# A change to a kernel

A Trainium2 kernel in raw Bass. Each change is traced through the code before it is run; then its result is given, and at the end why.

## The inputs

From the reference program:

~~~python
kernel_name = 'mk_xattn_ffn_d4_seqx_r8_1718f1'
~~~

The reference program's inputs, by name, type and shape:

~~~text
x: float32 [16, 128, 128]
ctx_1024: float32 [16, 128, 128]
L0_xattn_Wq: float32 [128, 128]
L0_xattn_Wkv: float32 [128, 256]
L0_xattn_Wproj: float32 [128, 128]
L0_xattn_q_gamma: float32 [8]
L0_xattn_k_gamma: float32 [8]
L0_ffn_weight: float32 [128, 128]
L0_ffn_ln_gamma: float32 [128]
L0_ffn_ln_beta: float32 [128]
L1_xattn_Wq: float32 [128, 8]
L1_xattn_bq: float32 [8]
L1_xattn_Wout: float32 [128, 128]
L1_xattn_bout: float32 [128]
L1_ffn_cn_w1: float32 [128, 128]
L1_ffn_cn_b1: float32 [128]
L1_ffn_cn_w2: float32 [128, 64]
L1_ffn_cn_b2: float32 [64]
L1_ffn_cn_w3: float32 [64, 32]
L1_ffn_cn_b3: float32 [32]
L1_ffn_cn_w4: float32 [32, 1]
L1_ffn_cn_b4: float32 [1]
L1_ffn_gc_w1: float32 [128, 64]
L1_ffn_gc_b1: float32 [64]
L1_ffn_gc_w2: float32 [64, 32]
L1_ffn_gc_b2: float32 [32]
L1_ffn_gc_w3: float32 [32, 1]
L1_ffn_gc_b3: float32 [1]
L1_ffn_adaptive_range: float32 [1]
L2_xattn_Wq: float32 [128, 128]
L2_xattn_bq: float32 [128]
L2_xattn_Wk: float32 [128, 128]
L2_xattn_bk: float32 [128]
L2_xattn_Wv: float32 [128, 128]
L2_xattn_bv: float32 [128]
L2_xattn_Wo: float32 [128, 128]
L2_xattn_bo: float32 [128]
L2_ffn_w1s: float32 [128, 512]
L2_ffn_w2s: float32 [128, 512]
L2_ffn_w3s: float32 [512, 128]
L2_ffn_W1: float32 [8, 128, 512]
L2_ffn_W2: float32 [8, 128, 512]
L2_ffn_W3: float32 [8, 512, 128]
L2_ffn_Wg: float32 [128, 8]
L3_xattn_Wq: float32 [128, 128]
L3_xattn_bq: float32 [128]
L3_xattn_Wk: float32 [128, 128]
L3_xattn_bk: float32 [128]
L3_xattn_Wv: float32 [128, 128]
L3_xattn_bv: float32 [128]
L3_xattn_Wo: float32 [128, 128]
L3_xattn_bo: float32 [128]
L3_ffn_w1: float32 [512, 128]
L3_ffn_b1: float32 [512]
L3_ffn_w2: float32 [128, 512]
L3_ffn_b2: float32 [128]
~~~

## The kernel

This version passes the check below. Parts that the changes do not touch are left out, as marked.

~~~python
from contextlib import ExitStack
import numpy as np
import concourse.bass as bass
from concourse import mybir
ALU = mybir.AluOpType
ACT = mybir.ActivationFunctionType
AX = mybir.AxisListType
F32 = mybir.dt.float32
BF16 = mybir.dt.bfloat16
I32 = mybir.dt.int32
U32 = mybir.dt.uint32
P = 128
B = 16
H, HD = 16, 8
CB = 4
NC = B // CB
CW = CB * P
# ... lines 18 to 23 left out
FK = FF // P
NX = B + NE - 1
NT = B + NX
T1 = B // 2
# ... lines 28 to 34 stand in the diff
def past(n):
    return n + 1 + LEAD
def past_dma(n, dmas=1):
    return 16 * dmas * (n + 1 + LEAD)
class Chain:
    def __init__(self, eng, sem):
        self.eng, self.sem, self.done = eng, sem, 0
        self.it, self.per, self.at = None, 0, 0
    def step(self, ins):
        ins.then_inc(self.sem, 1)
        self.at += 1
        self.eng.wait_ge(self.sem, self.count())
# ... lines 47 to 57 left out
def make_constants():
    c = {}
    eye = np.eye(P, dtype=np.float32)
    p = np.arange(P)
    c["ident"] = eye
    half, d, place = p // 64, (p % 64) // 8, p % 8
# ... lines 64 to 71 stand in the diff
        for pair in range(2):
            for part in range(2):
                selr[64 * h + 2 * pair + part, pair, :] = 1.0
    c["selr"] = selr.reshape(P, 2 * P)
# ... lines 76 to 80 left out
    for to, fr, s in ((0, 2, 1), (1, 3, -1), (2, 0, -1), (3, 1, 1)):
# ... lines 82 to 84 left out
    c["before"] = (p[:, None] < p[None, :]).astype(np.float32)
    c["first"] = np.broadcast_to(NE - np.arange(NE, dtype=np.float32), (P, NE))
    c["tile_rows"] = np.broadcast_to(P * np.arange(B, dtype=np.float32), (P, B))
    c["tile_no"] = np.broadcast_to(np.arange(NX, dtype=np.float32), (P, NX))
# ... lines 89 to 95 stand in the diff
ST_FFN0, ST_CORR, ST_TWIST, ST_MOE, ST_BIT = 1, 2, 3, 5, 7
K_TOP = int(2 * np.log(256))
# ... lines 98 to 108 left out
def build_program(nc, I, out):
    with ExitStack() as ctx:
        def sb(name, shape, dt=F32):
            return ctx.enter_context(nc.sbuf_tensor(name, shape, dt))
        def sem(name):
            return ctx.enter_context(nc.semaphore(name))
# ... lines 115 to 119 left out
        bank = [t[:, u, :] for t in (score_ps, *prob_ps, chain_ps) for u in range(2)]
        x_sb = sb("x_sb", [P, B, P])
        cst = sb("cst", [P, sum(CWIDTH)])
        C = {}
# ... lines 124 to 127 left out
        ident = C["ident"]
# ... lines 129 to 137 left out
        xT = sb("xT", [P, 2, CW])
        ctx_in = sb("ctx_in", [P, 2, CB, P])
        wraw = sb("wraw", [P, 12, P])
        wq = sb("wq", [P, 3, P])
        wk = sb("wk", [P, 3, P])
        wvo3 = sb("wvo3", [P, 2, P])
        colraw = sb("colraw", [P, 8])
# ... lines 145 to 151 stand in the diff
        negm = sb("negm", [P, 2, 2, 8])
        mpad = sb("mpad", [P, 2, GH, P], BF16)
        maxrows = sb("maxrows", [P, GH * P], BF16)
        selb = sb("selb", [P, 2, P], BF16)
        probs = sb("probs", [P, 2, 2 * GH * P])
# ... lines 157 to 162 stand in the diff
        rs1 = sb("rs1", [P, B])
        lnrow = sb("lnrow", [P, 2, P])
# ... lines 165 to 168 left out
        ones_sq = sb("ones_sq", [P, P])
        mean_sq = sb("mean_sq", [P, P])
        w_c = sb("w_c", [P, HD])
        bq_c = sb("bq_c", [P, HD])
# ... lines 173 to 175 left out
        k1 = sb("k1", [P, P])
# ... lines 177 to 192 left out
        rn = tws
        bvb = mm2
# ... lines 195 to 205 left out
        ctxT = spare_slot(4).rearrange("p (c n) -> p c n", c=NC)
# ... lines 207 to 215 left out
        xs = sb("xs", [P, 2, P])
# ... lines 217 to 237 left out
        qk_dram = [dram(f"qk_parts{l}", [2, NC, 2, 3, P // 2, CW], BF16) for l in range(3)]
        v_dram = [dram(f"v_rows{l}", [NC, P, CB * (H // 2) * VW]) for l in range(3)]
        s_cst, s_cst2 = sem("s_cst"), sem("s_cst2")
        s_x = [sem(f"s_x{c}") for c in range(NC)]
# ... lines 242 to 248 stand in the diff
            s = sem(name)
            s_lead.append((s, per))
# ... lines 251 to 257 stand in the diff
        s_vb = [item(f"s_vb{l}") for l in range(3)]
        s_vst = [item(f"s_vst{u}", 16) for u in range(4)]
        s_stk = [sem(f"s_stk{c}") for c in range(NC)]
        s_stk0 = [sem(f"s_stk_first{c}") for c in range(NC)]
        s_sc, s_max, s_mparts, s_mtp, s_mt = item("s_sc"), item("s_max"), item("s_mparts"), item("s_mtp"), item("s_mt")
        s_xb, s_pad = sem("s_xb"), sem("s_pad")
        s_mhi, s_rden = item("s_mhi"), item("s_rden")
        s_oc, s_or = item("s_oc"), item("s_or")
        s_st, s_exp, s_av, s_norm = item("s_st"), item("s_exp"), item("s_av"), item("s_norm")
        s_atp, s_atc, s_y, s_xup = item("s_atp"), item("s_atc"), item("s_y"), item("s_xup")
        s_done = sem("s_done")
        s_out = sem("s_out")
        s_rp = item("s_rp")
        s_k1p, s_k1 = item("s_k1p"), item("s_k1")
        s_pe1, s_dve1, s_act1 = sem("s_pe1"), sem("s_dve1"), sem("s_act1")
        s_skew = sem("s_skew")
        s_w5e = sem("s_w5e")
        s_w5, s_w7, s_zero = sem("s_w5"), sem("s_w7"), sem("s_zero")
        s_rows, s_scat = sem("s_rows"), sem("s_scat")
        s_gath = [sem(f"s_gath{c}") for c in range(NC)]
# ... lines 278 to 284 left out
        s_bclip = sem("s_bit_clip")
        s_w1 = sem("s_w1")
        s_c1, s_g1, s_c2, s_g2, s_c3, s_g3, s_c4, s_g4, s_cyc, s_twp, s_tws = (
            item(f"s_tw_{k}") for k in ("p1", "g1", "p2", "g2", "p3", "g3", "p4", "g4", "cyc", "twp", "tws"))
        s_dve = sem("s_dve")
        s_sp = sem("s_sp")
        block = ctx.enter_context(nc.Block())
        loads0, loads = [], []
        xcols = xall[:].rearrange("p b t -> p (b t)")
        CN = {1: w_cn[:, 0:P], 2: w_cn[:, P:P + 64], 3: w_cn[0:64, P + 64:P + 96], 4: w_cn[0:32, P + 96:2 * P + 96]}
        GC = {1: w_gc[:, 0:64], 2: w_gc[0:64, 64:96], 3: w_gc[0:32, 96:96 + P]}
        def col(name):
            return I[name].rearrange("(p a) -> p a", a=1)
        def row(name):
            return I[name].rearrange("(a n) -> a n", a=1)
        wsrc = [I["L0_xattn_Wq"], I["L0_xattn_Wkv"][:, 0:P], I["L0_xattn_Wkv"][:, P:2 * P], I["L0_xattn_Wproj"]]
        for l in (1, 2):
# ... lines 302 to 308 stand in the diff
                      (colraw[:, 5 + l:6 + l], col(f"{ATT[l]}_bv")),
                      (borow[:, l, :], row(f"{ATT[l]}_bo").broadcast_to([P, P]))]
        loads += [(w_c[:], I["L1_xattn_Wq"]), (bq_c[:], row("L1_xattn_bq").broadcast_to([P, HD]))]
        loads_mid = [(w_f0[:], I["L0_ffn_weight"]),
              (lnrow[:, 0, :], row("L0_ffn_ln_gamma").broadcast_to([P, P])),
              (lnrow[:, 1, :], row("L0_ffn_ln_beta").broadcast_to([P, P])),
              (wout_c[:], I["L1_xattn_Wout"]), (bout_c[:], row("L1_xattn_bout").broadcast_to([P, P]))]
        loads1 = [(CN[1], I["L1_ffn_cn_w1"]), (CN[2], I["L1_ffn_cn_w2"]), (CN[3], I["L1_ffn_cn_w3"]),
# ... lines 317 to 334 left out
        loads7 = [(wb[:, 0, :].rearrange("p (k d) -> p k d", k=FK), w3rows(I["L3_ffn_w1"])), (wb[:, 1, :], I["L3_ffn_w2"]),
                  (b1row[:], row("L3_ffn_b1").broadcast_to([P, FF])), (b2row[:], row("L3_ffn_b2").broadcast_to([P, P]))]
        def wv(l):
            return wraw[:, 4 * l + 2, :] if l < 2 else wvo3[:, 0, :]
        def wo(l):
            return wraw[:, 4 * l + 3, :] if l < 2 else wvo3[:, 1, :]
        RMS_JOBS = 2 * NC
        K_JOBS = 2 * NC
        def job_late(c, l):
            return RMS_JOBS + 2 * c + l - 1
        def qjob(l, c):
            return RMS_JOBS + K_JOBS + (l - 1) * NC + c
        def vjob(l, c):
            return c if l == 0 else NC + 2 * c + l - 1
        def tjob(st, c):
            return 2 * c + 1 if st == 0 else NC * (1 + st) + c
        def proj(n):
            return bank[4 + n % 2][:]
# ... lines 353 to 377 stand in the diff
            for half in range(2):
                sp.dma_start(dst[half].rearrange("s p n -> p s n"), parts[64 * half:64 * half + 64, u]).then_inc(s_stored[u], 16)
        def of_rms(m):
# ... lines 381 to 405 stand in the diff
            act.activation(ms[:, m % 2, :], ms[:, m % 2, :], ACT.Sqrt, bias=eps6[:, 0:1]).then_inc(s_root, 1)
        def dve_meansq(dve, m):
            dve.wait_ge(s_sq, past(m))
            dve.tensor_reduce(ms[:, m % 2, :], sq[:].rearrange("p (g l d) -> p (g l) d", g=8, d=HD), AX.X, ALU.add).then_inc(s_ms, 1)
        def dve_normed(dve, ch, m):
            inv = ms[:, m % 2, :]
# ... lines 412 to 418 stand in the diff
            pe.wait_ge(s_ctx[c % 2], 16 * (c // 2 + 1))
            pe.wait_ge(s_xT, past(2 * c - 2))
            for k in range(CB):
                mm = pe.transpose(bank[0][:, k * P:(k + 1) * P], ctx_in[:, c % 2, k, :], ident)
            mm.then_inc(s_tr, 1)
        def pe_x_columns(pe, c):
            pe.wait_ge(s_xn, past(c))
            pe.wait_ge(s_xT, past(2 * c - 1))
            for k in range(CB):
                mm = pe.transpose(bank[1][:, k * P:(k + 1) * P], xn[:, c % 2, k, :], ident)
            mm.then_inc(s_tr, 1)
        def act_prep_columns(act, t):
            c = t // 2
            act.wait_ge(s_tr, past(t))
# ... lines 433 to 465 stand in the diff
            sp.dma_start(v_dram[l][c], v_out[:, v % 4].rearrange("p a w -> p (a w)")).then_inc(s_vst[v % 4], 16)
        def values_stored(sp, v):
            sp.wait_ge(s_vst[v % 4], past_dma(v // 4))
        STK_DMAS = 13
        def sp_load(sp, l, c, w, sem=None):
            slot = (q_slot, k_slot)[w][c]
            for half in range(2):
                for turn, s0 in enumerate(((0, 1, 0), (0, 0, 1))[w]):
                    r0 = 64 * half + 16 * turn
                    sp.dma_start(slot[r0:r0 + 16].rearrange("p h b t -> p (h b t)"),
                                 qk_dram[l][w, c, half, s0:s0 + 2].rearrange("s (d h) n -> (s d) (h n)", h=8)
                                 ).then_inc(sem or s_stk[c], 16)
        def sp_load_values(sp, l, c):
            sp.dma_start(v_in[:, c % 2].rearrange("p a w -> p (a w)"), v_dram[l][c]).then_inc(s_stk[c], 16)
# ... lines 480 to 523 left out
        def pe_values(pe, l, b, pair):
            n = B * l + b
            pe.wait_ge(s_exp, past(2 * n + pair))
            if pair == 0:
                pe.wait_ge(s_xup, past(upd(ST_ATT[l], max(b - 2, -1))))
# ... lines 529 to 534 left out
            mm.then_inc(s_av, 1)
        def pe_rows_of_heads(pe, l, b):
            n = B * l + b
            pe.wait_ge(s_oc, past(n))
            for g in range(2):
                mm = pe.transpose(chain_of(n)[:, (2 + g) * P:(3 + g) * P], o_sb[:, n % 2, g * P:(g + 1) * P], ident)
            mm.then_inc(s_or, 1)
        def pe_attT(pe, l, b):
            n = B * l + b
            pe.wait_ge(s_norm, past(n))
# ... lines 545 to 550 stand in the diff
            n = B * l + b
# ... lines 552 to 559 left out
        def dve_maxlo(dve, l, b):
            n = B * l + b
            dve.wait_ge(s_mhi, past(n))
            dve.tensor_tensor(max_parts(n, 1), negm[:, n % 2].rearrange("p a (f j) -> p a f j", f=2), max_parts(n, 0),
                              ALU.subtract).then_inc(s_mparts, 1)
# ... lines 565 to 568 left out
        def dve_recip(dve, l, b):
            n = B * l + b
            dve.wait_ge(s_or, past(n))
            dve.reciprocal(rden[:].rearrange("p (l f) -> p l f", f=2), heads_ps(n)[:, :, :, HD]).then_inc(s_rden, 1)
# ... lines 573 to 600 left out
        def act_heads(act, l, b):
            n = B * l + b
            act.wait_ge(s_av, past(2 * n + 1))
            act.wait_ge(s_or, past(n - 2))
            act.activation(o_sb[:, n % 2, :], chain_of(n)[:, 0:2 * P], ACT.Copy).then_inc(s_oc, 1)
        def act_attT(act, l, b):
# ... lines 607 to 609 left out
            act.activation(attT[:, n % 2, :], chain_of(n)[:, 0:P], ACT.Copy).then_inc(s_atc, 1)
        def act_maxima(act, l, b):
# ... lines 612 to 614 left out
            act.activation(maxrows[:], prob_ps[0][:, 0, 0:GH * P // 2].bitcast(BF16), ACT.Copy).then_inc(s_mt, 1)
        def act_exp(act, l, b, pair):
            n = B * l + b
            act.wait_ge(s_st, past(2 * (2 * n + pair) + 1))
            act.wait_ge(s_av, past(2 * (n - 1) + pair))
            act.activation(probs[:, pair, :], prob_ps[pair][:].rearrange("p f n -> p (f n)"), ACT.Exp,
                           scale=float(1 / np.sqrt(HD))).then_inc(s_exp, 1)
# ... lines 622 to 649 stand in the diff
                stored(sp, qjob(l, c))
                sp_load(sp, l, c, 0)
        def batches(i):
            return [i + k if 0 <= i + k < B else None for k in (-2, -1, 0, 1)]
# ... lines 654 to 666 stand in the diff
                if one is not None:
# ... lines 668 to 686 left out
        def attention_dve(dve, ch, l):
# ... lines 688 to 695 stand in the diff
                if ahead is not None:
# ... lines 697 to 722 left out
        def attention_sp(sp, l):
            def left(c):
                sp.wait_ge(s_av, past(2 * (B * l + c * CB + CB - 1) + 1))
# ... lines 726 to 738 stand in the diff
            cs = slice(c * CB, (c + 1) * CB)
# ... lines 740 to 746 left out
        def dve_rows(dve, st, c):
            u = c % 2
            rstd_ready(dve, norm(st), c)
            dve.wait_ge(s_tr, past(tjob(st, c - 2) if st == 0 else tjob(st, c) - 2))
# ... lines 751 to 755 left out
        def pe_columns(pe, t, u, src):
            pe.wait_ge(s_xn, past(t - NC))
            pe.wait_ge(s_xT, past(t - 2))
# ... lines 759 to 761 left out
        def act_columns(act, t, u):
            act.wait_ge(s_tr, past(t))
            act.activation(xT[:, u, :], bank[u][:], ACT.Copy).then_inc(s_xT, 1)
# ... lines 765 to 773 left out
        def dve_update_chunk(dve, ch, st, c, rp, scale=None):
# ... lines 775 to 782 left out
            ins.then_inc(s_xup, CB)
            dve.wait_ge(s_xup, past(upd(st, c * CB + CB - 1)))
# ... lines 785 to 787 left out
        def over(row, n):
            return row.unsqueeze(1).broadcast_to([P, n, row.shape[1]])
        def ffn0_dve(dve, ch):
            st = ST_FFN0
            dve.wait_ge(s_wmid, 16 * len(loads_mid))
# ... lines 793 to 798 left out
            for c in range(NC):
# ... lines 800 to 802 left out
                for k in range(CB):
                    b = c * CB + k
                    ins = dve.tensor_scalar(xall[:, b, :], x_sb[:, b, :], mv[:, b, 0:1], rs1[:, b:b + 1],
                                            ALU.subtract, ALU.mult)
                ch.step(ins)
                xc = xall[:, c * CB:(c + 1) * CB, :]
# ... lines 809 to 814 stand in the diff
            beta, gain, lo = sc[:, 3:4], sc[:, 4:5], sc[:, 5:6]
# ... lines 816 to 822 left out
            gam, to_q, to_y = sc[:, 6:7], sc[:, 7:8], sc[:, 8:9]
# ... lines 824 to 828 left out
            dve.drain().then_inc(s_dve1, 1)
            lim = float(np.float32(128.0 - 1e-5))
            def rows(c):
                dve.wait_ge(s_tr, past(tjob(st, c) - 2))
# ... lines 833 to 836 left out
                rows(c)
# ... lines 838 to 843 stand in the diff
            pe.wait_ge(s_dve1, DVE1["amax_col"])
            pe.transpose(bank[6][0:1, 0:P], sc[:, 1:2], ident).then_inc(s_pe1, 1)
# ... lines 846 to 849 left out
            for c in range(NC):
                if c + 1 < NC:
                    pe_columns(pe, tjob(ST_FFN0, c + 1), (c + 1) % 2, xn)
                pe.wait_ge(s_xup, bank_used(ST_FFN0, c))
# ... lines 854 to 858 left out
        def corr_dve(dve, ch):
# ... lines 860 to 871 left out
            ch.step(dve.drain())
# ... lines 873 to 1197 left out
            def step(j, u, turn, up, down, e=None, ahead=False):
                if up is not None:
                    pe_up(pe, j + 1, 1 - u, up, e)
                if turn is not None:
                    pe_tileT(pe, j + 2, u, turn)
                if down is not None:
                    pe_down(pe, j - 1, 1 - u, down)
                e = expert(pe, j + 2) if ahead else None
                pe_gT(pe, j, u)
                return e
# ... lines 1208 to 1347 left out
        def bit_dve(dve, ch):
# ... lines 1349 to 1379 left out
            def bias(c, k):
# ... lines 1381 to 1474 left out
        def bit_act(act):
# ... lines 1476 to 1491 left out
            for c in range(NC + 1):
                if c < NC:
                    act.wait_ge(s_tr, past(tjob(st, c)))
                    act.activation(xqT[:, c % 2, :], bank[c % 2][:, 0:CW // 2].bitcast(BF16), ACT.Copy).then_inc(s_xT, 1)
# ... lines 1496 to 1502 left out
        def bit_pool(pool):
            for c in range(NC):
                q = bq[:, c % 3]
                if c == 0:
                    pool.tensor_tensor(xall[:], x_sb[:], over(b2row[:], B), ALU.add).then_inc(s_xb, 1)
# ... lines 1508 to 1516 left out
        def _(sp):
# ... lines 1518 to 1520 left out
            for t, s in loads0[0::2]:
                sp.dma_start(t, s).then_inc(s_w0, 16)
            context(sp, 1)
# ... lines 1524 to 1531 stand in the diff
                    context(sp, c + 2)
                sp_store(sp, 2 * c, qk_dram[0][1, c])
                sp_values(sp, 0, c)
                sp_store(sp, 2 * c + 1, qk_dram[0][0, c])
# ... lines 1536 to 1558 stand in the diff
            queries_sp(sp, 2)
# ... lines 1560 to 1565 left out
            sp.wait_ge(s_w1, 16 * len(loads1))
            sp.wait_ge(s_w5, 16 * len(loads5))
            sp.wait_ge(s_w5e, 16 * len(loads5e))
            sp.wait_ge(s_w7, 16 * len(loads7))
            sp.wait_ge(s_out, 16 * NC)
        @block.gpsimd
        def _(pool):
# ... lines 1573 to 1578 left out
            pool.memset(v_out.rearrange("p u a (f w) -> p u a f w", f=3)[:, :, :, 0:3:2, HD:HD + 1], 1.0).then_inc(s_early, 1)
            for c in range(NC):
                pool_rstd_chunk(pool, 0, c)
            pool.memset(ones_row[:], 1.0).then_inc(s_const, 1)
            pool.memset(ones_sq[:], 1.0).then_inc(s_const, 1)
# ... lines 1584 to 1590 stand in the diff
                    sp_load(pool, 0, c, w, s_stk0[c])
            after_att = [norm(st) + 1 for st in ST_ATT]
            for n in range(norm(ST_BIT) + 2):
# ... lines 1594 to 1596 left out
                for l in range(3):
                    if n == norm(ST_ATT[l]):
                        if l > 0:
                            pool.wait_ge(s_xn, past(tjob(ST_ATT[l], NC - 1) - NC))
                            pool.wait_ge(s_bor, 1)
                            pool.tensor_tensor(x_sb[:], x_sb[:], over(borow[:, l, :], B), ALU.add).then_inc(s_xb, 1)
                        attention_pool(pool, l)
                        if l == 0:
                            pool.dma_start(rows_dram[T1:T2].rearrange("n t d -> t n d"), over(skew[:], NX)).then_inc(s_zero, 16)
# ... lines 1606 to 1609 left out
        def _(act):
            x_chunk(act, 0)
            for t, s in loads0[1::2]:
                act.dma_start(t, s).then_inc(s_w0, 16)
# ... lines 1614 to 1643 stand in the diff
            queries_act(act, 1)
# ... lines 1645 to 1647 left out
            attention_act(act, 2)
            bit_act(act)
# ... lines 1650 to 1716 stand in the diff
            dve.wait_ge(s_w1, 16 * len(loads1))
# ... lines 1718 to 1725 left out
            dve.drain().then_inc(s_done, 1)
        @block.tensor
# ... lines 1728 to 1769 stand in the diff
            pe.wait_ge(s_w1, 16 * len(loads1))
# ... lines 1771 to 1793 left out
~~~

## The check

Each version is built for the chip and then run in the instruction-level simulator with its race detector on. The run must end, and the outputs must be finite and agree with the reference within bounds. A version can fail by a data race, a semaphore race, a deadlock, NaN or inf, wrong values, a read of memory that it has not written, or a refusal by the build. The simulator fills memory that was never written with NaN and refuses most reads of bytes that still belong to an earlier tile. The race detector takes semaphore waits and drains, with what follows from them, as order. Queue order serves between TensorE's matmuls and transposes, except in the row-tile case below; on another engine it does not order a compute instruction's write after an earlier compute instruction's read, whatever the distance. It also counts as data races, when nothing orders them, two engines on one PSUM bank and 32-partition quadrant, reads included; two matmuls from different row tiles of one tiling mode into one bank and quadrant; and two Pool instructions in which different Q7 cores both read or both write the same 16 partitions, the cores being counted from each operand's start partition. A wait on an engine's compute instruction covers its earlier compute instructions. Most reads of SBUF or PSUM bytes last written under another tensor's name are refused, padding included.

## Change 1, to the kernel above

~~~diff
--- before.py
+++ after.py
@@ -28,7 +28,7 @@
 T2 = T1 + NX
 EPS = 1e-5
 NS = 4
-NP = 3
+NP = 4
 LEAD = 16
 def upd(st, b):
     return B * st + b
@@ -64,8 +64,6 @@
     head = 2 * place + half
     perm = np.zeros((P, P), np.float32)
     perm[head * HD + d, p] = 1.0
-    c["spread_d"] = np.zeros((P, P), np.float32)
-    c["spread_d"][d, p] = 1.0
     c["perm"] = perm
     selr = np.zeros((P, 2, P), np.float32)
     for h in range(2):
@@ -89,7 +87,7 @@
     return c
 CONSTS = make_constants()
 CORDER = list(CONSTS)
-CEARLY = 2
+CEARLY = 1
 CWIDTH = [CONSTS[k].shape[1] for k in CORDER]
 ATT = {0: "L0_xattn", 1: "L2_xattn", 2: "L3_xattn"}
 ST_ATT = (0, 4, 6)
@@ -145,7 +143,6 @@
         colbias = sb("colbias", [P, 8])
         borow = sb("borow", [P, 3, P])
         sq = sb("sq", [P, CW])
-        resid = sb("resid", [P, 2, CW])
         parts = sb("parts", [P, NP, 3, CW], BF16)
         k_own = sb("k_own", [P, 2, 8, CB, P], BF16)
         v_in = sb("v_in", [P, 2, CB * H // 2, VW])
@@ -157,6 +154,9 @@
         o_sb = sq[:].rearrange("p (u n) -> p u n", u=2)
         rden = sb("rden", [P, H])
         ms = sb("ms", [P, 2, CB * H])
+        negid = sb("negid", [P, P], BF16)
+        gam = sb("gam", [P, 2, HD])
+        wkg = sb("wkg", [P, P])
         att = sb("att", [P, 2, P])
         attT = sb("attT", [P, 2, P])
         xall = sb("xall", [P, B, P])
@@ -242,7 +242,7 @@
         s_w0, s_w, s_wmid = sem("s_w0"), sem("s_w"), sem("s_wmid")
         s_ctx = [sem("s_ctx_even"), sem("s_ctx_odd")]
         s_early, s_const = sem("s_early"), sem("s_const")
-        s_wt0, s_wprep0 = sem("s_wt0"), sem("s_wprep0")
+        s_wprep0 = sem("s_wprep0")
         s_wt, s_wprep = sem("s_wt"), sem("s_wprep")
         s_lead = []
         def item(name, per=1):
@@ -251,7 +251,7 @@
             return s
         s_var, s_rstd = item("s_var"), item("s_rstd")
         s_xn, s_tr, s_xT = item("s_xn"), item("s_tr"), item("s_xT")
-        s_proj, s_hi, s_r1, s_mid, s_lo = item("s_proj"), item("s_hi"), item("s_r1"), item("s_mid"), item("s_lo")
+        s_proj, s_hi, s_r1, s_mid, s_r2, s_lo = (item(f"s_{k}") for k in ("proj", "hi", "r1", "mid", "r2", "lo"))
         s_rr, s_sq, s_ms, s_root, s_rms = item("s_rr"), item("s_sq"), item("s_ms"), item("s_root"), item("s_rms")
         s_stored = [item(f"s_stored{k}", 32) for k in range(NP)]
         s_vp, s_bor, s_borp = item("s_vp"), sem("s_bor"), sem("s_borp")
@@ -302,7 +302,7 @@
             wsrc += [I[f"{ATT[l]}_{w}"] for w in ("Wq", "Wk", "Wv", "Wo")]
         for i, s in enumerate(wsrc):
             (loads0 if i < 3 else loads).append((wraw[:, i, :], s))
-        loads0 += [(colraw[0:HD, 0:1], col("L0_xattn_q_gamma")), (colraw[0:HD, 1:2], col("L0_xattn_k_gamma"))]
+        loads0 += [(gam[:, k, :], row(f"L0_xattn_{w}_gamma").broadcast_to([P, HD])) for k, w in enumerate("qk")]
         for l in (1, 2):
             loads += [(colraw[:, 2 * l:2 * l + 1], col(f"{ATT[l]}_bq")),
                       (colraw[:, 2 * l + 1:2 * l + 2], col(f"{ATT[l]}_bk")),
@@ -353,25 +353,27 @@
         def stored(eng, n):
             eng.wait_ge(s_stored[n % NP], past_dma(n // NP, 2))
         def pe_project(pe, n, w, xs):
-            pe.wait_ge(s_r1, past(n - 2))
+            pe.wait_ge(s_lo, past(n - 2))
             pe.matmul(proj(n), w, xs, start=True, stop=True).then_inc(s_proj, 1)
-        def act_hi(act, n, bias=0.0, scale=1.0):
+        def pe_less_hi(pe, n):
+            pe.wait_ge(s_hi, past(n))
+            pe.matmul(proj(n), negid[:], parts[:, n % NP, 1, :], start=False, stop=True, skip_group_check=True).then_inc(s_r1, 1)
+        def pe_less_mid(pe, n):
+            pe.wait_ge(s_mid, past(n))
+            pe.matmul(proj(n), negid[:], parts[:, n % NP, 0, :], start=False, stop=True, skip_group_check=True).then_inc(s_r2, 1)
+        def act_hi(act, n, bias=0.0):
             act.wait_ge(s_proj, past(n))
             stored(act, n - NP)
-            act.activation(parts[:, n % NP, 1, :], proj(n), ACT.Identity, bias=bias, scale=scale).then_inc(s_hi, 1)
-        def act_mid(act, n):
+            act.activation(parts[:, n % NP, 1, :], proj(n), ACT.Identity, bias=bias).then_inc(s_hi, 1)
+        def act_mid(act, n, bias=0.0):
             act.wait_ge(s_r1, past(n))
-            act.activation(parts[:, n % NP, 0, :], resid[:, n % 2, :], ACT.Identity).then_inc(s_mid, 1)
-        def dve_r1(dve, n, op, scalar):
-            r, hi = resid[:, n % 2, :], parts[:, n % NP, 1, :]
-            dve.wait_ge(s_lo, past(n - 2))
-            dve.wait_ge(s_hi, past(n))
-            dve.scalar_tensor_tensor(out=r, in0=proj(n), scalar=scalar, in1=hi,
-                                     op0=op, op1=ALU.subtract).then_inc(s_r1, 1)
-        def dve_lo(dve, n):
-            dve.wait_ge(s_mid, past(n))
-            dve.tensor_tensor(parts[:, n % NP, 2, :], resid[:, n % 2, :], parts[:, n % NP, 0, :],
-                              ALU.subtract).then_inc(s_lo, 1)
+            act.activation(parts[:, n % NP, 0, :], proj(n), ACT.Identity, bias=bias).then_inc(s_mid, 1)
+        def dve_mid(dve, n, bias=0.0):
+            dve.wait_ge(s_r1, past(n))
+            dve.tensor_scalar(parts[:, n % NP, 0, :], proj(n), bias, None, ALU.add).then_inc(s_mid, 1)
+        def act_lo(act, n, bias=0.0):
+            act.wait_ge(s_r2, past(n))
+            act.activation(parts[:, n % NP, 2, :], proj(n), ACT.Identity, bias=bias).then_inc(s_lo, 1)
         def sp_store(sp, n, dst):
             u = n % NP
             sp.wait_ge(s_lo, past(n))
@@ -381,25 +383,31 @@
             return m // 2, m % 2 == 0
         def grouped(t):
             return t.rearrange("p (g d l) -> p g d l", g=8, d=HD)
+        def square_ps(m):
+            return bank[6 if m % 2 == 0 else 3]
+        def normed_ps(m):
+            return bank[2 + m % 2]
         def pe_rms_rows(pe, m):
             c, is_k = of_rms(m)
             xs = ctxT[:, c, :] if is_k else xT[:, c % 2, :]
             pe.wait_ge(s_xT, past(m))
+            pe.wait_ge(s_sq, past(m - 2))
             pe.wait_ge(s_rms, past(m - 2))
-            for k in range(CB):
-                mm = pe.matmul(bank[2 + m % 2][:, k * P:(k + 1) * P], xs[:, k * P:(k + 1) * P],
-                               (wk if is_k else wq)[:, 0, :], start=True, stop=True)
+            for ps, w in ((square_ps(m), wk[:, 0, :]), (normed_ps(m), wkg[:])) if is_k else ((normed_ps(m), wq[:, 0, :]),):
+                for k in range(CB):
+                    mm = pe.matmul(ps[:, k * P:(k + 1) * P], xs[:, k * P:(k + 1) * P], w, start=True, stop=True)
             mm.then_inc(s_rr, 1)
         def pe_rms_columns(pe, m):
             pe.wait_ge(s_rms, past(m))
-            pe.wait_ge(s_r1, past(m - 2))
+            pe.wait_ge(s_lo, past(m - 2))
             for k in range(CB):
-                mm = pe.transpose(proj(m)[:, k * P:(k + 1) * P], rn[:, m % 2, k * P:(k + 1) * P], ident)
+                mm = pe.matmul(proj(m)[:, k * P:(k + 1) * P], rn[:, m % 2, k * P:(k + 1) * P], ident,
+                               start=k == 0, stop=k == CB - 1)
             mm.then_inc(s_proj, 1)
         def act_square(act, m):
             act.wait_ge(s_rr, past(m))
             act.wait_ge(s_ms, past(m - 1))
-            act.activation(sq[:].rearrange("p (g l d) -> p g d l", g=8, d=HD), grouped(bank[2 + m % 2][:]), ACT.Square,
+            act.activation(sq[:].rearrange("p (g l d) -> p g d l", g=8, d=HD), grouped(square_ps(m)[:]), ACT.Square,
                            scale=float(1 / np.sqrt(HD))).then_inc(s_sq, 1)
         def act_root(act, m):
             act.wait_ge(s_ms, past(m))
@@ -412,7 +420,7 @@
             dve.wait_ge(s_root, past(m))
             ch.step(dve.reciprocal(inv, inv))
             dve.wait_ge(s_proj, past(m - 2))
-            dve.tensor_tensor(grouped(rn[:, m % 2, :]), grouped(bank[2 + m % 2][:]),
+            dve.tensor_tensor(grouped(rn[:, m % 2, :]), grouped(normed_ps(m)[:]),
                               inv.rearrange("p (g l) -> p g l", g=8).unsqueeze(2).broadcast_to([P, 8, HD, 8]),
                               ALU.mult).then_inc(s_rms, 1)
         def pe_ctx_columns(pe, c):
@@ -433,33 +441,25 @@
             if t % 2 == 1:
                 act.wait_ge(s_rr, past(t - 4))
             act.activation(ctxT[:, c, :] if t % 2 == 0 else xT[:, c % 2, :], bank[t % 2][:], ACT.Copy).then_inc(s_xT, 1)
+        def value_ps(l):
+            return bank[6 if l == 1 else 7]
         def pe_values_rows(pe, l, c):
-            v = vjob(l, c)
-            if l == 0:
-                pe.wait_ge(s_vb[0], past(c - 2))
-            elif c > 0:
-                pe.wait_ge(s_vb[l], past(c - 1))
+            pe.wait_ge(s_vb[l], past(c - 1))
             for k in range(CB):
-                mm = pe.matmul(bank[6 + v % 2][:, k * P:(k + 1) * P], ctxT[:, c, k * P:(k + 1) * P], wv(l),
+                mm = pe.matmul(value_ps(l)[:, k * P:(k + 1) * P], ctxT[:, c, k * P:(k + 1) * P], wv(l),
                                start=True, stop=True)
             mm.then_inc(s_vp, 1)
-        def value_slots(v):
+        def value_slots(l, v):
             o = v_out[:, v % 4].rearrange("p a (h w) -> p a h w", h=3)[:, :, 0:3:2, 0:HD]
-            return o, bank[6 + v % 2][:].rearrange("p (a h d) -> p a h d", h=2, d=HD)
+            return o, value_ps(l)[:].rearrange("p (a h d) -> p a h d", h=2, d=HD)
         def value_slot_free(eng, v):
             eng.wait_ge(s_vst[v % 4], past_dma(v // 4 - 1))
         def act_values(act, l, c):
             v = vjob(l, c)
             act.wait_ge(s_vp, past(v))
             value_slot_free(act, v)
-            o, i = value_slots(v)
+            o, i = value_slots(l, v)
             act.activation(o, i, ACT.Copy).then_inc(s_vb[l], 1)
-        def dve_values(dve, l, c):
-            v = vjob(l, c)
-            dve.wait_ge(s_vp, past(v))
-            value_slot_free(dve, v)
-            o, i = value_slots(v)
-            dve.tensor_copy(o, i).then_inc(s_vb[l], 1)
         def sp_values(sp, l, c):
             v = vjob(l, c)
             sp.wait_ge(s_vb[l], past(c))
@@ -545,6 +545,8 @@
             pe.transpose(chain_of(n)[:, 0:P], att[:, n % 2, :], ident).then_inc(s_atp, 1)
         def pe_outproj(pe, l, b):
             n = B * l + b
+            if n == 0:
+                pe.wait_ge(s_w, 16 * len(loads))
             pe.wait_ge(s_atc, past(n))
             pe.matmul(chain_of(n)[:, P:2 * P], attT[:, n % 2, :], wo(l), start=True, stop=True).then_inc(s_y, 1)
         def dve_max(dve, l, b, pair):
@@ -622,28 +624,101 @@
         def queries_pe(pe, l):
             pe_columns(pe, tjob(ST_ATT[l], 0), 0, xn)
             for c in range(NC):
+                pe.wait_ge(s_xT, past(tjob(ST_ATT[l], c)))
+                pe_project(pe, qjob(l, c), wq[:, l, :], xT[:, c % 2, :])
+                pe_less_hi(pe, qjob(l, c))
                 if c + 1 < NC:
                     pe_columns(pe, tjob(ST_ATT[l], c + 1), (c + 1) % 2, xn)
-                pe.wait_ge(s_xT, past(tjob(ST_ATT[l], c)))
-                pe_project(pe, qjob(l, c), wq[:, l, :], xT[:, c % 2, :])
+                pe_less_mid(pe, qjob(l, c))
         def queries_act(act, l):
             bias = colbias[:, 2 * l:2 * l + 1]
             act_columns(act, tjob(ST_ATT[l], 0), 0)
             for c in range(NC):
+                act_hi(act, qjob(l, c), bias)
                 if c + 1 < NC:
-                    if c > 0:
-                        act.wait_ge(s_proj, past(qjob(l, c - 1)))
                     act_columns(act, tjob(ST_ATT[l], c + 1), (c + 1) % 2)
-                act_hi(act, qjob(l, c), bias=bias)
-                act_mid(act, qjob(l, c))
+                act_lo(act, qjob(l, c), bias)
         def queries_dve(dve, l):
             bias = colbias[:, 2 * l:2 * l + 1]
             dve_rows(dve, ST_ATT[l], 0)
             for c in range(NC):
                 if c + 1 < NC:
                     dve_rows(dve, ST_ATT[l], c + 1)
-                dve_r1(dve, qjob(l, c), ALU.add, bias)
-                dve_lo(dve, qjob(l, c))
+                dve_mid(dve, qjob(l, c), bias)
+        def permuted(t):
+            return t.rearrange("p (l f d) -> p f d l", f=2, d=HD)
+        def by_half(t):
+            return t.rearrange("p (f d l) -> p f d l", f=2, d=HD)
+        def late_pe(pe):
+            pe.wait_ge(s_w, 16 * len(loads))
+            pe.wait_ge(s_xup, past(upd(ST_ATT[0], B - 1)))
+            for k in range(4):
+                pe.transpose(bank[6][:, k * P:(k + 1) * P], wraw[:, 8 + k, :], ident)
+            pe.matmul(bank[7][:, 2:6], C["perm"], colraw[:, 2:6], start=True, stop=True).then_inc(s_wt, 1)
+            for b in range(B):
+                mm = pe.matmul(bank[3][:, b * HD:(b + 1) * HD], ctxT[:, b // CB, (b % CB) * P:(b % CB + 1) * P], w_c[:],
+                               start=True, stop=True)
+            mm.then_inc(s_k1p, 1)
+            pe.wait_ge(s_wprep, 1)
+            for l in (1, 2):
+                mm = pe.matmul(bank[2][:, (l - 1) * P:l * P], bvb[:, l - 1, :], wo(l), start=True, stop=True)
+            mm.then_inc(s_borp, 1)
+            for j in range(K_JOBS + 1):
+                n, c, l = RMS_JOBS + j, j // 2, 1 + j % 2
+                if j < K_JOBS:
+                    pe_project(pe, n, wk[:, l, :], ctxT[:, c, :])
+                if j > 0:
+                    pe_less_mid(pe, n - 1)
+                if j < K_JOBS:
+                    pe_values_rows(pe, l, c)
+                    pe_less_hi(pe, n)
+            pe.wait_ge(s_lo, past(RMS_JOBS + K_JOBS - 1))
+            for l in (1, 2):
+                pe.wait_ge(s_vb[l], past(NC - 1))
+            pe.wait_ge(s_k1, past(0))
+            pe.wait_ge(s_bor, 1)
+        def late_act(act):
+            act.wait_ge(s_w, 16 * len(loads))
+            act.wait_ge(s_const, 6)
+            for w, k in ((wq, 0), (wk, 1)):
+                act.activation(by_half(w[:, 1, :]), permuted(wraw[:, 4 + k, :]), ACT.Copy)
+            for l in (1, 2):
+                act.activation(bvb[:, l - 1, :], ones_sq[:], ACT.Copy, scale=colraw[:, 5 + l:6 + l])
+            act.wait_ge(s_wt, 1)
+            for w, k in ((wq, 0), (wk, 1)):
+                act.activation(by_half(w[:, 2, :]), permuted(bank[6][:, k * P:(k + 1) * P]), ACT.Copy)
+            act.activation(wvo3[:].rearrange("p k n -> p (k n)"), bank[6][:, 2 * P:4 * P], ACT.Copy)
+            act.activation(colbias[:, 2:6], bank[7][:, 2:6], ACT.Copy)
+            act.drain().then_inc(s_wprep, 1)
+            act.wait_ge(s_wprep, 1)
+            def kb(j):
+                l = 1 + j % 2
+                return colbias[:, 2 * l + 1:2 * l + 2]
+            for j in range(K_JOBS + 1):
+                n = RMS_JOBS + j
+                if j < K_JOBS:
+                    act_hi(act, n, kb(j))
+                if j > 0:
+                    act_lo(act, n - 1, kb(j - 1))
+                if j < K_JOBS:
+                    act_values(act, 1 + j % 2, j // 2)
+                    act_mid(act, n, kb(j))
+        def late_dve(dve):
+            dve.wait_ge(s_borp, 1)
+            dve.tensor_tensor(borow[:, 1:3, :], borow[:, 1:3, :],
+                              bank[2][:, 0:2 * P].rearrange("p (k n) -> p k n", k=2), ALU.add).then_inc(s_bor, 1)
+            dve.wait_ge(s_k1p, past(0))
+            dve.tensor_tensor(k1[:].rearrange("p (b d) -> p b d", d=HD), bank[3][:, 0:P].rearrange("p (b d) -> p b d", d=HD),
+                              over(bq_c[:], B), ALU.add).then_inc(s_k1, 1)
+        def late_sp(sp):
+            for c in range(NC):
+                for l in (1, 2):
+                    sp_store(sp, job_late(c, l), qk_dram[l][1, c])
+                    sp_values(sp, l, c)
+            for n in range(RMS_JOBS + K_JOBS - NP, RMS_JOBS + K_JOBS):
+                stored(sp, n)
+            for v in range(2 * NC, 3 * NC):
+                values_stored(sp, v)
         def queries_sp(sp, l):
             for c in range(NC):
                 sp_store(sp, qjob(l, c), qk_dram[l][0, c])
@@ -654,13 +729,12 @@
         def attention_pe(pe, l):
             if l == 0:
                 pe.wait_ge(s_xT, past(2 * NC - 1))
-                pe.wait_ge(s_k1, past(NC - 1))
-                pe.wait_ge(s_r1, past(RMS_JOBS + K_JOBS - 1))
-                for k in (1, 2):
-                    pe.wait_ge(s_vb[k], past(NC - 1))
+                pe.wait_ge(s_rms, past(RMS_JOBS - 1))
+                pe.wait_ge(s_lo, past(RMS_JOBS - 1))
+                pe.wait_ge(s_vb[0], past(NC - 1))
             else:
                 pe.wait_ge(s_xT, past(tjob(ST_ATT[l], NC - 1)))
-                pe.wait_ge(s_r1, past(qjob(l, NC - 1)))
+                pe.wait_ge(s_lo, past(qjob(l, NC - 1)))
             pe.wait_ge(s_pad, l + 1)
             for i in range(-1, B + 2):
                 two, one, this, ahead = batches(i)
@@ -688,8 +762,7 @@
             if l > 0:
                 dve.wait_ge(s_xb, l)
             else:
-                for k in (1, 2):
-                    dve.wait_ge(s_vb[k], past(NC - 1))
+                dve.wait_ge(s_vb[0], past(NC - 1))
             dve.memset(chain_ps[:, :, 0:2 * P], 0.0).then_inc(s_pad, 1)
             for i in range(-1, B + 2):
                 two, one, this, ahead = batches(i)
@@ -726,13 +799,13 @@
             for c in range(2):
                 left(c)
                 sp_load_values(sp, l, c + 2)
-            if l + 1 < 3:
-                for c in range(NC):
-                    left(c)
-                    if c < 2 or l + 1 < 2:
-                        sp_load(sp, l + 1, c, 1)
-                    if c >= 2:
-                        sp_load_values(sp, l + 1, c - 2)
+        def next_keys_sp(sp, l):
+            for c in range(NC):
+                sp.wait_ge(s_av, past(2 * (B * l + c * CB + CB - 1) + 1))
+                if c < 2 or l + 1 < 2:
+                    sp_load(sp, l + 1, c, 1)
+                if c >= 2:
+                    sp_load_values(sp, l + 1, c - 2)
         def rstd_ready(eng, n, c):
             eng.wait_ge(s_rstd, past(NC * n + c))
         def pool_rstd_chunk(pool, n, c):
@@ -809,6 +882,7 @@
                 ch.step(dve.tensor_tensor(xc, xc, over(lnrow[:, 0, :], CB), ALU.mult))
                 ch.step(dve.tensor_tensor(xc, xc, over(lnrow[:, 1, :], CB), ALU.add))
                 ch.step(dve.tensor_reduce(amax[:, c:c + 1], flat(xc), AX.X, ALU.max, apply_absolute_value=True))
+            late_dve(dve)
             dve.tensor_reduce(sc[:, 1:2], amax[:], AX.X, ALU.max).then_inc(s_dve1, 1)
             dve.wait_ge(s_pe1, PE1["amaxT"])
             dve.tensor_reduce(sc[0:1, 2:3], bank[6][0:1, 0:P], AX.X, ALU.max).then_inc(s_dve1, 1)
@@ -838,6 +912,7 @@
             for c in range(NC):
                 dve_update_chunk(dve, ch, st, c, c, scale=to_y)
         def ffn0_pe(pe):
+            late_pe(pe)
             pe.wait_ge(s_wmid, 16 * len(loads_mid))
             pe.wait_ge(s_dve1, DVE1["wabs0"])
             pe.matmul(bank[5][:, 0:1], ones_sq[:], sc[:, 0:1], start=True, stop=True).then_inc(s_pe1, 1)
@@ -1524,8 +1599,6 @@
             for c in range(1, NC):
                 x_chunk(sp, c)
             sp.dma_start(cst[:, early:], I["consts"][:, early:]).then_inc(s_cst2, 16)
-            for t, s in loads:
-                sp.dma_start(t, s).then_inc(s_w, 16)
             for c in range(NC):
                 if c + 2 < NC:
                     sp.wait_ge(s_tr, past(2 * c))
@@ -1536,23 +1609,18 @@
                 if 1 <= c < 3:
                     values_stored(sp, c - 1)
                     sp_load_values(sp, 0, c - 1)
-            for c in range(NC):
-                for l in (1, 2):
-                    sp_store(sp, job_late(c, l), qk_dram[l][1, c])
-                    sp_values(sp, l, c)
-            for group, s_group in ((loads_mid, s_wmid), (loads1, s_w1), (loads7, s_w7)):
+            for group, s_group in ((loads, s_w), (loads_mid, s_wmid), (loads1, s_w1), (loads7, s_w7)):
                 for t, s in group:
                     sp.dma_start(t, s).then_inc(s_group, 16)
-            for n in range(RMS_JOBS + K_JOBS - NP, RMS_JOBS + K_JOBS):
-                stored(sp, n)
-            for v in range(2 * NC, 3 * NC):
-                values_stored(sp, v)
             attention_sp(sp, 0)
+            late_sp(sp)
+            next_keys_sp(sp, 0)
             corr_sp(sp)
             queries_sp(sp, 1)
             for t, s in loads5:
                 sp.dma_start(t, s).then_inc(s_w5, 16)
             attention_sp(sp, 1)
+            next_keys_sp(sp, 1)
             for t, s in loads5e:
                 sp.dma_start(t, s).then_inc(s_w5e, 16)
             moe_sp(sp)
@@ -1584,7 +1652,8 @@
             pool.memset(mean_sq[:], 1.0 / (B * HD)).then_inc(s_const, 1)
             pool.memset(mpad[:], 0.0).then_inc(s_const, 1)
             pool.memset(skew[:], 0.0).then_inc(s_const, 1)
-            pool.wait_ge(s_const, 5)
+            pool.memset(colraw[:, 0:2], 0.0).then_inc(s_const, 1)
+            pool.wait_ge(s_const, 6)
             for c in range(NC):
                 for w in (1, 0):
                     stored(pool, 2 * c + 1 - w)
@@ -1614,30 +1683,20 @@
             act.wait_ge(s_early, 4)
             act_prep_columns(act, 0)
             act.wait_ge(s_wprep0, 1)
-            for i in range(RMS_JOBS + 1):
+            for i in range(RMS_JOBS + 2):
                 if i < RMS_JOBS:
                     act_square(act, i)
-                if i > 0:
-                    act_hi(act, i - 1, scale=colbias[:, i % 2:i % 2 + 1])
-                if i < RMS_JOBS:
                     act_root(act, i)
                 if i + 1 < RMS_JOBS:
                     act_prep_columns(act, i + 1)
-                if i > 0:
-                    act_mid(act, i - 1)
+                if i > 1:
+                    act_lo(act, i - 2)
+                if 0 < i <= RMS_JOBS:
+                    act_hi(act, i - 1)
                 if i < RMS_JOBS and i % 2 == 0:
                     act_values(act, 0, i // 2)
-            act.wait_ge(s_wprep, 1)
-            for j in range(K_JOBS + 1):
-                n = RMS_JOBS + j
-                if j < K_JOBS:
-                    l = 1 + j % 2
-                    act_hi(act, n, bias=colbias[:, 2 * l + 1:2 * l + 2])
-                    if l == 1:
-                        act_values(act, 1, j // 2)
-                if j > 0:
-                    act_mid(act, n - 1)
             attention_act(act, 0)
+            late_act(act)
             columns_act(act, ST_FFN0)
             corr_act(act)
             twist_act(act)
@@ -1650,67 +1709,36 @@
         @block.vector
         def _(dve):
             ch = Chain(dve, s_dve)
-            def permuted(t):
-                return t.rearrange("p (l f d) -> p f d l", f=2, d=HD)
-            def by_half(t):
-                return t.rearrange("p (f d l) -> p f d l", f=2, d=HD)
             dve.wait_ge(s_cst, 16)
             dve.tensor_copy(identb[:], ident)
+            dve.tensor_scalar(negid[:], ident, -1.0, None, ALU.mult)
             dve.wait_ge(s_w0, 16 * len(loads0))
             for w, k in ((wq, 0), (wk, 1)):
                 dve.tensor_copy(by_half(w[:, 0, :]), permuted(wraw[:, k, :]))
-            dve.wait_ge(s_wt0, 1)
-            dve.tensor_copy(colbias[:, 0:2], bank[7][:, 0:2]).then_inc(s_wprep0, 1)
+            ch.step(dve.tensor_tensor(gam[:, 0, :], gam[:, 0, :], gam[:, 1, :], ALU.mult))
+            dve.tensor_tensor(by_half(wkg[:]), by_half(wk[:, 0, :]),
+                              gam[:, 0, :].unsqueeze(1).unsqueeze(3).broadcast_to([P, 2, HD, 8]), ALU.mult).then_inc(s_wprep0, 1)
             dve.wait_ge(s_early, 2)
             for c in range(2):
                 dve.wait_ge(s_x[c], 16)
                 dve_stats_of(dve, ch, range(c * CB, (c + 1) * CB))
             dve_rows(dve, 0, 0)
-            for i in range(RMS_JOBS + 1):
+            for i in range(RMS_JOBS + 2):
                 c = i // 2
                 if i < RMS_JOBS:
                     dve_meansq(dve, i)
-                if i > 0:
-                    dve_r1(dve, i - 1, ALU.mult, colbias[:, i % 2:i % 2 + 1])
+                if i > 1:
+                    dve_mid(dve, i - 2)
                 if i < RMS_JOBS:
                     dve_normed(dve, ch, i)
-                if i > 0:
-                    dve_lo(dve, i - 1)
                 if i % 2 == 0 and c + 2 < NC:
                     dve.wait_ge(s_x[c + 2], 16)
                     dve_stats_of(dve, ch, range((c + 2) * CB, (c + 3) * CB))
                 if i % 2 == 1 and c + 1 < NC:
                     dve_rows(dve, 0, c + 1)
-            dve.wait_ge(s_w, 16 * len(loads))
-            dve.wait_ge(s_const, 5)
-            for w, k in ((wq, 0), (wk, 1)):
-                dve.tensor_copy(by_half(w[:, 1, :]), permuted(wraw[:, 4 + k, :]))
-            for l in (1, 2):
-                dve.tensor_scalar(bvb[:, l - 1, :], ones_sq[:], colraw[:, 5 + l:6 + l], None, ALU.mult)
-            dve.wait_ge(s_wt, 1)
-            for w, k in ((wq, 0), (wk, 1)):
-                dve.tensor_copy(by_half(w[:, 2, :]), permuted(bank[6][:, k * P:(k + 1) * P]))
-            dve.tensor_copy(wvo3[:].rearrange("p k n -> p (k n)"), bank[6][:, 2 * P:4 * P])
-            dve.tensor_copy(colbias[:, 2:6], bank[7][:, 2:6])
+            dve.wait_ge(s_const, 6)
             dve.wait_ge(s_cst2, 16)
-            dve.tensor_copy(selb[:].rearrange("p a n -> p (a n)"), C["selr"])
-            dve.drain().then_inc(s_wprep, 1)
-            for j in range(K_JOBS + 1):
-                n, c, l = RMS_JOBS + j, j // 2, 1 + j % 2
-                if j < K_JOBS:
-                    if j == 0:
-                        dve.wait_ge(s_borp, 1)
-                        dve.tensor_tensor(borow[:, 1:3, :], borow[:, 1:3, :],
-                                          bank[2][:, 0:2 * P].rearrange("p (k n) -> p k n", k=2), ALU.add).then_inc(s_bor, 1)
-                    dve_r1(dve, n, ALU.add, colbias[:, 2 * l + 1:2 * l + 2])
-                    if l == 2:
-                        dve_values(dve, 2, c)
-                        dve.wait_ge(s_k1p, past(c))
-                        dve.tensor_tensor(k1[:, c * (CB * HD):(c + 1) * (CB * HD)].rearrange("p (b d) -> p b d", d=HD),
-                                          bank[2 + c % 2][:, 0:CB * HD].rearrange("p (b d) -> p b d", d=HD),
-                                          over(bq_c[:], CB), ALU.add).then_inc(s_k1, 1)
-                if j > 0:
-                    dve_lo(dve, n - 1)
+            ch.step(dve.tensor_copy(selb[:].rearrange("p a n -> p (a n)"), C["selr"]))
             attention_dve(dve, ch, 0)
             ffn0_dve(dve, ch)
             corr_dve(dve, ch)
@@ -1728,42 +1756,23 @@
         def _(pe):
             pe.wait_ge(s_cst, 16)
             pe_ctx_columns(pe, 0)
-            pe.wait_ge(s_w0, 16 * len(loads0))
-            pe.matmul(bank[7][:, 0:2], C["spread_d"][0:HD, :], colraw[0:HD, 0:2], start=True, stop=True).then_inc(s_wt0, 1)
             pe.wait_ge(s_wprep0, 1)
-            for i in range(RMS_JOBS + 1):
+            for i in range(RMS_JOBS + 2):
                 if i < RMS_JOBS:
                     pe_rms_rows(pe, i)
-                    if i % 2 == 0:
-                        pe_values_rows(pe, 0, i // 2)
+                if i > 1:
+                    pe_less_hi(pe, i - 2)
+                if i < RMS_JOBS and i % 2 == 0:
+                    pe_values_rows(pe, 0, i // 2)
                 if i + 1 < RMS_JOBS:
                     if i % 2 == 0:
                         pe_x_columns(pe, (i + 1) // 2)
                     else:
                         pe_ctx_columns(pe, (i + 1) // 2)
-                if i > 0:
+                if 0 < i <= RMS_JOBS:
                     pe_rms_columns(pe, i - 1)
-            pe.wait_ge(s_w, 16 * len(loads))
-            pe.wait_ge(s_vb[0], past(NC - 1))
-            for k in range(4):
-                pe.transpose(bank[6][:, k * P:(k + 1) * P], wraw[:, 8 + k, :], ident)
-            pe.matmul(bank[7][:, 2:6], C["perm"], colraw[:, 2:6], start=True, stop=True).then_inc(s_wt, 1)
-            pe.wait_ge(s_wprep, 1)
-            pe.wait_ge(s_rms, past(RMS_JOBS - 1))
-            for l in (1, 2):
-                mm = pe.matmul(bank[2][:, (l - 1) * P:l * P], bvb[:, l - 1, :], wo(l), start=True, stop=True)
-            mm.then_inc(s_borp, 1)
-            for j in range(K_JOBS):
-                c, l = j // 2, 1 + j % 2
-                pe_project(pe, RMS_JOBS + j, wk[:, l, :], ctxT[:, c, :])
-                pe_values_rows(pe, l, c)
-                if l == 2:
-                    pe.wait_ge(s_bor, 1)
-                    pe.wait_ge(s_k1, past(c - 2))
-                    for k in range(CB):
-                        mm = pe.matmul(bank[2 + c % 2][:, k * HD:(k + 1) * HD], ctxT[:, c, k * P:(k + 1) * P], w_c[:],
-                                       start=True, stop=True)
-                    mm.then_inc(s_k1p, 1)
+                if i > 1:
+                    pe_less_mid(pe, i - 2)
             attention_pe(pe, 0)
             ffn0_pe(pe)
             corr_pe(pe)
~~~

### Trace

1. Hunks in order.
- Constants: NP becomes 4, `spread_d` goes, CEARLY becomes 1.
- SBUF: `resid` goes; `negid`, `gam` and `wkg` come. Semaphores: `s_wt0` goes, `s_r2` comes.
- `loads0` takes broadcast gammas.
- The three-way bf16 split: `pe_less_hi` and `pe_less_mid` subtract inside PSUM banks 4 and 5; `act_lo` and `dve_mid` replace the residual code.
- RMS: `square_ps` (banks 6, 3), `normed_ps` (banks 2, 3), a matmul in place of the transpose.
- Values: `value_ps` (bank 6 for l=1, else 7), ACT only.
- Outproj waits for `s_w` at n=0. Queries are reordered.
- New `late_pe/act/dve/sp` run after attention 0. The waits of `attention_pe` and `attention_dve` shrink, and `next_keys_sp` is split off.
- SP issues `loads` later. Pool gets a sixth `s_const` memset. The engine bodies follow.

2. Space and names. `resid` frees 4096 B per partition and `spread_d` 512 B. Growth is 3072 (parts) + 256 + 64 + 512 = 3904 B, so the total shrinks. `gam` is also assigned in `ffn0_dve`, but that name is local to that function; the `loads0` comprehension sees the tensor.

3. First reads of the new operands. `negid` is written by DVE after `s_cst`. `gam[:, 0]` is multiplied after `s_w0`, and `ch.step` waits for it, which also covers the earlier `wk[:, 0]` copy before `wkg` reads it. `wkg` then increments `s_wprep0`, covering `negid`, `wq` and `wkg`; PE waits `s_wprep0`. Closed.

4. Is the gamma arithmetic right? Squares of K come from `wk`, the normalised value from `wkg` = wk·gq·gk, and Q carries no gamma. The dot product is the same. The layout is (f d l) with gamma broadcast over f and l, matching `by_half`.

5. Accumulation bits. `pe_rms_columns` uses `start=k == 0`: the first matmul clears the whole bank's bits, and the other three find clear bits and overwrite, as the Trainium skill's PSUM page states for a first matmul's zero region. All 512 columns end with bits set, so `pe_less_hi` with `start=False` adds. With four starts, three blocks would have lost their bits. `pe_project` covers 512 columns in one start. Could the other proj bank's start hurt? Banks 4 and 5 are separate. The operands are bf16 on both sides. hi = bf16(x+b), mid = bf16(x−hi+b), lo = x−hi−mid+b: correct.

6. Ordering of each bank during the split: hi read → `s_hi` → PE adds → `s_r1` → mid read → `s_mid` → PE adds → `s_r2` → lo read → `s_lo`, and the next writer of that bank waits `s_lo(n-2)`. No two engines meet in a bank.

7. RMS loop by hand.
- i=0: PE rows 0, values 0 (its wait is past(-1)=16, the lead), x columns. ACT square, root, prep 1, values 0.
- i=1: PE rows 1, ctx columns, `rms_columns(0)`; ACT hi(0) needs proj 0.
- i=4: PE rows 4 (sq 2, rms 2), less_hi(2) needs hi(2) from ACT i=3, values 2, x columns, rms_columns(3) needs lo(1) from ACT i=3, less_mid(2) needs mid(2). DVE i=4 does meansq 4 (square 4 needs only rows 4), then mid(2). ACT prep 5 needs PE's transposes, which precede rms_columns(3); then lo(2), hi(3). No cycle.
- i=8: less_hi(6), rms_columns(7), less_mid(6). i=9: less_hi(7), less_mid(7), lo(7). Every job gets all three parts.

8. RMS banks. For Q, bank 3 holds both square and normed; DVE reads it only after `s_root`, hence after ACT's square. K squares use bank 6, guarded by `s_sq(m-2)`; values use bank 7, guarded by `s_vb[0]`. Slot reuse: `stored(n-4)` with four slots gives the right sem and count (n=4: slot 0, past_dma(0,2)=544, lead 512 plus 32).

9. Entry to attention 0. DVE's memset of banks 6 and 7 follows its own `s_sq` waits and `s_vb[0]`. PE waits `s_rms`, `s_lo`, `s_vb[0]` and `s_pad`, freeing banks 2 to 7. `selb` is stepped before the pad memset that increments `s_pad`. `wraw[:, 3]` now arrives late; `pe_outproj` at n=0 waits `s_w`, and SP issues `loads` before `attention_sp(0)`.

10. `late_pe`. It waits `s_xup` past(15)=32, which follows the last exp, AV and update, so the attention banks are free. `C["perm"]` belongs to the `s_cst2` load; DVE waited `s_cst2` before those updates, so the same wait orders it. Banks 6 and 7 go to ACT, whose drain raises `s_wprep`; values reuse the banks after it. Bank 2 is read by DVE after `s_borp`, bank 3 after `s_k1p`. The ending waits (`s_lo`, both `s_vb`, `s_k1`, `s_bor`) free all banks before `ffn0_pe` writes banks 5 and 6.

11. Late loop. j=0: proj 8, values, less_hi 8; ACT hi 8, values, mid 8. j=1: proj 9, less_mid 8, values, less_hi 9; ACT hi 9, lo 8, values, mid 9. j=4: hi 12 waits stored(8), issued by `late_sp` after lo 8. Last, j=8: less_mid 15, lo 15. No cycle. `s_mid` is raised by DVE, then ACT, then DVE, but each handover passes through `s_r2`/`s_lo` and `s_r1`, so the increments are ordered.

12. Does `late_dve` sit too late? PE needs it only at the end of `late_pe`. The printed DVE lines before it wait on loads and chains; lines 793–798 and 800–802 are left out, and a `s_pe1` wait there would deadlock. The first printed one is after it, `PE1["amaxT"]`.

13. SP. `late_sp` waits jobs 12–15 and values 8–11; the per-slot counts cover 8–11 and 4–7. `next_keys_sp(0)` then reads DRAM that has landed. Its `s_av` waits are past values.

14. Queries. `act_columns(c+1)` overwrites `xT` last read by project c−1; the dropped `s_proj` wait is replaced by `act_hi(c)`, which waits proj c. `colbias` reaches DVE through PE's `s_wprep` wait and `s_r1`.

15. Lifetimes. `ctxT` (a `spare_slot(4)` view), `bvb = mm2` and `wraw` now live through attention 0, while `loads_mid`, `loads1` and `loads7` are issued earlier. Printed destinations carry other names; the definitions of `spare_slot`, `mm2` and `wb` are left out. No overlap is shown.

16. Legality. ACT `Copy` with a `[P,1]` scale fits ACTIVATE's per-partition pointer scale. DVE's `tensor_scalar` has one PSUM input. The Pool memset of `colraw[:, 0:2]` touches columns no DMA writes.

17. Forecast: no fault follows from the printed lines. The riskiest access is the in-place `start=False` add in banks 4 and 5, closed by `start=k == 0` together with the `s_hi`/`s_mid`/`s_lo` waits. The remaining risk is a hidden alias or a hidden wait. The version should pass.

Verdict before the run: it passes the check (chance of passing: 77 in 100).

### Result

The version passed the check.

## Why change 1 passed

A near version failed with a data race:

~~~text
RaceCondition: Single-core race (core 0)
READ(wraw) without proper synchronization with prior op WRITE(wraw) that updates s_w to 16, but this READ only waited on s_w >= 0. The prior op is SDMA packets on HWDGE queue of SP (qSPDynamicHW) engines 0,1,2,3,4,5,6,7,8,9,10,11,12,13,14,15 (#34 on engine 0).
Prior Instruction I-102 :  SP DMACopy out=[dt.float32@wraw_set+384:[[1536, 128], [1, 128]]] in=[dt.float32@in_L0_xattn_Wproj_set:[[128, 128], [1, 128]]] queue=qSPDynamicHW mode=Copy oob_is_err=True cce_op=AluOpType.bypass single_packet=False ant_dge_precooked=True  update:S[s_w]+=16
[cut]
~~~

From that version to this one:

~~~diff
--- before.py
+++ after.py
@@ -546,4 +546,6 @@
         def pe_outproj(pe, l, b):
             n = B * l + b
+            if n == 0:
+                pe.wait_ge(s_w, 16 * len(loads))
             pe.wait_ge(s_atc, past(n))
             pe.matmul(chain_of(n)[:, P:2 * P], attT[:, n % 2, :], wo(l), start=True, stop=True).then_inc(s_y, 1)
~~~

The change delays the weights. `for t, s in loads` used to be issued before the key and query stores; now SP issues it just before `attention_sp(sp, 0)`. The removed PE block also held `pe.wait_ge(s_w, 16 * len(loads))` ahead of `attention_pe(pe, 0)`; in the earlier kernel that wait protected every read of `wo(0)`. In this version `late_pe` waits on `s_w` only after attention 0, yet `pe_outproj` already reads `wo(0)`, which is `wraw[:, 3, :]`, within attention 0.

The added wait at `n == 0` closes this. One wait is enough: n=0 is the first outproj on PE's in-order queue, and it demands the full count of the semaphore that all of `loads` shares.

The near version lacks just these two lines. Its message names I-102, the DMA of `L0_xattn_Wproj` into `wraw_set+384` (slot 3 × 128 elements), and a read that waited only on `s_w >= 0`. The reader is cut off; it is likely the `pe_outproj` matmul. The rule, that a DMA's data may be read only after its completion semaphore's full increment, comes from the Trainium skill's DMA page; the message applies it.

On a chip. No chip run of this version is shown, and a pass in the simulator leaves that open.

The trace in hindsight. The forecast was right, and step 9 reached the deciding place: `wraw[:, 3]` arrives late and `pe_outproj` waits on `s_w` at n=0. It did not set that wait beside the one removed from the PE body, though step 10 onward covers the rest of the late work.

Step 7 is false in "square 4 needs only rows 4": `act_square` also has `act.wait_ge(s_ms, past(m - 1))`, so it needs mean-square 3 too, which DVE issued at i=3; no cycle results. Step 15 is false in listing `bvb = mm2` among the tensors that live through attention 0: `late_act` writes `bvb` after `attention_act(act, 0)` and `late_pe` reads it after that, so its lifetime starts later, while `ctxT` and `wraw` do span attention 0.

The other recounted figures hold: 3904 B, 544, 32, jobs 12–15, values 8–11. Steps 12 and 15 rested on left-out lines; the pass settles both doubts for the simulator, a hidden `s_pe1` wait and a hidden alias.

To carry over. When a load is issued later and its wait moves with the block that used to consume it, list every other reader of the same tensor, here the slot `wo(0)` of `wraw`, and check that each still has the full semaphore count before its first read.
